# A change to a kernel

A Trainium2 kernel in Tile for eight cores. Each change is traced through the code before it is run; then its result is given, and at the end why.

## The inputs

From the reference program:

~~~python
kernel_name = 'mk_adj_resnorm_d2_adj_128_e95858'
def setup_float32(seed: int = 0):
    np.random.seed(seed)
    _w = jnp.asarray
    def _rec_inputs():
        import jax
        import jax.numpy as jnp
        _gk = jax.random.key(0)
        x = -0.000929 + 1 * jax.random.normal(jax.random.fold_in(_gk, 1), (3327, 128), jnp.float32)
        _w = (1.0 + jnp.arange(3327, dtype=jnp.float32)) ** -0.5
        _w = _w / _w.mean()
        _pij = jnp.clip(0.00480914 * _w[:, None] * _w[None, :], 0.0, 1.0)
        _a = jax.random.uniform(jax.random.fold_in(_gk, 2), (3327, 3327)) < _pij
        _a = jnp.logical_or(_a, jnp.eye(3327, dtype=bool))
        _af = _a.astype(jnp.float32)
        adj = _af
        return x, adj
    x, adj = _rec_inputs()
    def _L0_gnn_setup():
        import jax, jax.numpy as jnp
        import numpy as np
        N = 8192
        D = 128
        EDGE_P = 0.005
        key = jax.random.key(0)
        kx, ka, kb = jax.random.split(key, 3)
        x = jax.random.normal(kx, (N, D), dtype=jnp.float32)
        adj = (jax.random.uniform(ka, (N, N)) < EDGE_P).astype(jnp.float32)
        adj = jnp.maximum(adj, jnp.eye(N, dtype=jnp.float32))
        beta = jax.random.uniform(kb, (1,), dtype=jnp.float32)
        return {'x': x, 'adj': adj, 'beta': beta}
    _L0_gnn_all = _L0_gnn_setup()
    _L0_gnn_in = {k: v for k, v in _L0_gnn_all.items() if k in ('beta', )}
    del _L0_gnn_all
    def _L1_gnn_setup():
        import jax, jax.numpy as jnp
        import numpy as np
        N = 1024
        D = 128
        H = 8
        key = jax.random.key(0)
        ks = jax.random.split(key, 7)
        s = (D * H) ** (-0.5)
        return {'x': jax.random.normal(ks[0], (N, D), dtype=jnp.float32), 'spatial_encoding': jax.random.normal(ks[1], (N, N), dtype=jnp.float32), 'edge_encoding': jax.random.normal(ks[2], (N, N), dtype=jnp.float32), 'Wq': jax.random.normal(ks[3], (D * H, D), dtype=jnp.float32) * s, 'Wk': jax.random.normal(ks[4], (D * H, D), dtype=jnp.float32) * s, 'Wv': jax.random.normal(ks[5], (D * H, D), dtype=jnp.float32) * s, 'Wo': jax.random.normal(ks[6], (D, D * H), dtype=jnp.float32) * s}
    _L1_gnn_all = _L1_gnn_setup()
    _L1_gnn_in = {k: v for k, v in _L1_gnn_all.items() if k in ('Wq', 'Wk', 'Wv', 'Wo', )}
    del _L1_gnn_all
    return {
        "x": x,
        "adj": adj,
        "L0_gnn_beta": _L0_gnn_in["beta"],
        "L1_gnn_Wq": _L1_gnn_in["Wq"],
        "L1_gnn_Wk": _L1_gnn_in["Wk"],
        "L1_gnn_Wv": _L1_gnn_in["Wv"],
        "L1_gnn_Wo": _L1_gnn_in["Wo"],
    }
def setup_inputs():
    return {k: jnp.asarray(v).astype(jnp.bfloat16) for k, v in setup_float32(0).items()}
~~~

## The kernel

This version passes the check below.

~~~python
import concourse.bass as bass
import concourse.tile as tile
from concourse import mybir
from concourse.masks import make_identity
from concourse.kernels.custom_comms.mesh import tile_mesh_allgather_device
N = 3327
NP = 3328
D = 128
H = 8
NT = 26
NBK = 7
BW = 480
WC = [60] * 6 + [56]
XW = NT * 60
HG = 4
GL = 417 * 128
PAD = 144
OTL = PAD + 53376
CH = 416
GROUPS = [list(range(8))]
BF = mybir.dt.bfloat16
F32 = mybir.dt.float32
ACTF = mybir.ActivationFunctionType
ALU = mybir.AluOpType
AX = mybir.AxisListType
PSUM = bass.MemoryType.PSUM
LR = 105
SAFE = 40.0
RT = [(0, 104), (104, 104), (208, 104), (312, 105)]
def input_shard_spec():
    return {}
def kernel(tc, ins, outs):
    nc = tc.nc
    x, adj, beta = ins["x"], ins["adj"], ins["L0_gnn_beta"]
    wq, wk, wv, wo = ins["L1_gnn_Wq"], ins["L1_gnn_Wk"], ins["L1_gnn_Wv"], ins["L1_gnn_Wo"]
    out = outs[0]
    scale = float(D) ** -0.5
    pid = nc.partition_id()
    r416 = pid * 416
    r56 = pid * 56
    row_first = (r416 + 3326) % 3327
    row_last = (r416 + 415) % 3327
    off = 128 - pid * 16
    qkv_d = [nc.dram_tensor(n, [H, GL], BF) for n in ("q_scr", "k_scr", "v_scr")]
    ot_d = nc.dram_tensor("o_scr", [H + 1, OTL], F32)
    shift_d = [nc.dram_tensor(f"shift{g}", [4, NP], BF) for g in range(HG)]
    e_in = [nc.dram_tensor(f"e_own{b}", [128, NT * w], BF) for b, w in enumerate(WC)]
    e_d = [nc.dram_tensor(f"e_all{b}", [8, 128, NT * w], BF) for b, w in enumerate(WC)]
    pools = []
    psum_pools = []
    def mkpool(name, bufs, **kw):
        p = tc.alloc_tile_pool(name=name, bufs=bufs, **kw)
        pools.append(p)
        return p
    persist = mkpool("persist", 1)
    lw = mkpool("lw", 1)
    epool = mkpool("epool", 2)
    qk = mkpool("qk", 2)
    ps_s = tc.alloc_tile_pool(name="ps_s", bufs=2, space=PSUM)
    ps_v = tc.alloc_tile_pool(name="ps_v", bufs=1, space=PSUM)
    pro = tc.alloc_tile_pool(name="pro", bufs=1)
    ident = persist.tile([128, 128], BF, name="ident")
    x1 = persist.tile([128, 4, D], F32, name="x1")
    woT = persist.tile([128, H, D], BF, name="woT")
    fin = persist.tile([128, 4, D], BF, name="fin")
    mhalf = persist.tile([128, 1], F32, name="mhalf")
    eps_l0 = persist.tile([128, 1], F32, name="eps_l0")
    x_nat = persist.tile([128, NT, D], BF, name="x_nat")
    xT = persist.tile([128, NP], BF, name="xT")
    nb = persist.tile([128, NP], F32, name="nb")
    xl = persist.tile([128, 4, D], BF, name="xl")
    xlT = persist.tile([128, 4, 128], BF, name="xlT")
    nl = persist.tile([128, 4], F32, name="nl")
    nl_bg = persist.tile([128, 4], F32, name="nl_bg")
    beta_bc = persist.tile([128, 1], F32, name="beta_bc")
    wT = [persist.tile([128, H, 128], BF, name=f"wT{i}") for i in range(3)]
    bnext = persist.tile([128, D], F32, name="bnext")
    bsend = persist.tile([128, D], F32, name="bsend")
    def load_rows(dst, src, t, eng):
        if t == 0:
            eng.dma_start(out=dst[0:1], in_=src[bass.ds(row_first, 1), :])
            eng.dma_start(out=dst[1:105], in_=src[bass.ds(r416, 104), :])
        elif t < 3:
            eng.dma_start(out=dst[0:105], in_=src[bass.ds(r416 + (104 * t - 1), 105), :])
        else:
            eng.dma_start(out=dst[0:104], in_=src[bass.ds(r416 + 311, 104), :])
            eng.dma_start(out=dst[104:105], in_=src[bass.ds(row_last, 1), :])
    deferred = [False]
    def later(f):
        if deferred[0]:
            return f
        f()
    def ln_a(h, nr):
        st = lw.tile([128, 6], F32, name="ln_st")
        mv = lw.tile([128, 2], F32, name="ln_mv", bufs=2)
        rs = lw.tile([128, 1], F32, name="ln_rs", bufs=2)
        nc.vector.bn_stats(out=st[:nr], in_=h)
        nc.vector.bn_aggr(out=mv[:nr], in_=st[:nr])
        nc.gpsimd.tensor_scalar(out=rs[:nr], in0=mv[:nr, 1:2], scalar1=1e-5, scalar2=None, op0=ALU.add)
        nc.gpsimd.tensor_tensor(out=rs[:nr], in0=rs[:nr], in1=mhalf[:nr], op=ALU.pow)
        return mv, rs
    def ln_b(h, nr, o, ln):
        nc.vector.tensor_scalar(out=o, in0=h, scalar1=ln[0][:nr, 0:1], scalar2=ln[1][:nr], op0=ALU.subtract, op1=ALU.mult)
    def big(name):
        return lw.tile([128, NP], BF, name=name, tag="big", bufs=3)
    def e_rows(b, dst, eng):
        if b < 6:
            eng.dma_start(out=dst[0:60], in_=adj[bass.ds(pid * 60 + BW * b, 60), :])
        else:
            eng.dma_start(out=dst[0:55], in_=adj[bass.ds(r56 + 2880, 55), :])
            eng.dma_start(out=dst[55:56], in_=adj[bass.ds((r56 + 2935) % 3327, 1), :])
    def e_load(b0):
        a = qk.tile([128, NP], BF, name="qT" if b0 == 0 else "kT") if b0 < 4 else big("adj_e") if b0 == 6 else pro.tile([128, NP], BF, name="xsq", tag="xsq")
        nc.gpsimd.memset(a[:, N:NP], 0.0)
        e_rows(b0, a[0:60, 0:N], nc.sync)
        if b0 < 6:
            e_rows(b0 + 1, a[60:120, 0:N], nc.sync)
        return a
    def stile(shape, dt):
        return ps_s.tile(shape, dt, name="s", tag="s")
    def l0_mask_a(adjt, nr, c0, w):
        md = lw.tile([128, CH], F32, name="madd", bufs=2)
        nc.gpsimd.tensor_scalar(out=md[:nr, 0:w], in0=adjt[:nr, c0:c0 + w], scalar1=1e9, scalar2=-1e9,
                                op0=ALU.mult, op1=ALU.add)
        return md
    def l0_mask_b(cs, md, nr, c0, w):
        nc.vector.scalar_tensor_tensor(out=cs[:nr, c0:c0 + w], in0=cs[:nr, c0:c0 + w], scalar=beta_bc[:nr],
                                       in1=md[:nr, 0:w], op0=ALU.mult, op1=ALU.add)
    def l0_softmax(st, nm=8, parts=1, mid=lambda: None):
        nr = st["nr"]
        mx = lw.tile([128, 1], F32, name="mx")
        nc.vector.tensor_reduce(out=mx[:nr], in_=st["mxs"][:nr, 0:nm], op=ALU.max, axis=AX.X, negate=True)
        pr = big("pr")
        nc.gpsimd.memset(pr[:, N:NP], 0.0)
        sm = lw.tile([128, 2], F32, name="sm")
        cuts = [0, N] if parts == 1 else [0, 13 * 128, N]
        for k in range(parts):
            c0, c1 = cuts[k], cuts[k + 1]
            nc.scalar.activation(out=pr[:nr, c0:c1], in_=st["cs"][:nr, c0:c1], func=ACTF.Exp, bias=mx[:nr], scale=1.0,
                                 accum_out=sm[:nr, k:k + 1])
        mid()
        if parts == 2:
            nc.vector.tensor_add(out=sm[:nr, 0:1], in0=sm[:nr, 0:1], in1=sm[:nr, 1:2])
        st["pr"], st["sm"] = pr, sm
        if parts == 2:
            st["prT"] = pro.tile([128, NT, 106], BF, name="prT")
        else:
            st["prT"] = lw.tile([128, NP], F32, name="cs")[:].bitcast(BF)[:, 0:NT * 106].rearrange("p (t n) -> p t n", n=106)
    def l0_tr(st, t0, n, mk):
        nr, n = st["nr"], min(n, NT - t0)
        p = mk([128, n, 128], BF)
        for k in range(n):
            nc.tensor.transpose(p[:, k, :nr], st["pr"][:nr, (t0 + k) * 128:(t0 + k + 1) * 128], ident[:nr, :nr])
        return later(lambda: nc.vector.tensor_copy(out=st["prT"][:, t0:t0 + n, :nr], in_=p[:, 0:n, :nr]))
    def l0_pv(st, t, mk, k0, k1):
        nr = st["nr"]
        if k0 == 0:
            st["po"] = mk([128, 128], F32)
        for k in range(k0, k1):
            nc.tensor.matmul(st["po"][:nr], st["prT"][:, k, :nr], x_nat[:, k, :], start=(k == 0), stop=(k == NT - 1))
    def l0_x(st, t):
        nr = st["nr"]
        rv = lw.tile([128, 1], F32, name="rv")
        nc.vector.reciprocal(out=rv[:nr], in_=st["sm"][:nr, 0:1])
        hh = lw.tile([128, D], F32, name="hh")
        nc.vector.scalar_tensor_tensor(out=hh[:nr], in0=st["po"][:nr], scalar=rv[:nr], in1=xl[:nr, t, :],
                                       op0=ALU.mult, op1=ALU.add)
        st["hh"] = hh
        st["ln"] = ln_a(hh[:nr], nr)
    def l0_y(st, t):
        nr = st["nr"]
        x1b = lw.tile([128, D], BF, name="x1b")
        ln_b(st["hh"][:nr], nr, x1b[:nr], st["ln"])
        ln_b(st["hh"][:nr], nr, x1[:nr, t, :], st["ln"])
        st["x1b"] = x1b
    def l0_x1t(st, mk):
        nr = st["nr"]
        p = mk([128, 128], BF)
        nc.tensor.transpose(p[:, :nr], st["x1b"][:nr], ident[:nr, :nr])
        st["x1T"] = lw.tile([128, 128], BF, name="x1T")
        return later(lambda: nc.vector.tensor_copy(out=st["x1T"][:, :nr], in_=p[:, :nr]))
    def l0_qkv(st, t, i, k, mk, use_act):
        nr, i0 = st["nr"], RT[t][0]
        q0 = 0 if t == 0 else 1
        p = mk([128, 512], F32)
        nc.tensor.matmul(p[:nr], st["x1T"][:, :nr], wT[i][:].rearrange("c h m -> c (h m)")[:, k * 512:(k + 1) * 512],
                         start=True, stop=True)
        def out():
            qs = lw.tile([128, 4, 128], BF, name="qs", bufs=5)
            o = qs[:nr].rearrange("p h m -> p (h m)")
            if use_act:
                nc.scalar.copy(out=o, in_=p[:nr])
            else:
                nc.vector.tensor_copy(out=o, in_=p[:nr])
            nc.sync.dma_start(out=qkv_d[i][4 * k:4 * k + 4, (i0 + q0) * 128:(i0 + nr) * 128].rearrange("h (i m) -> i h m", m=128),
                              in_=qs[q0:nr])
        return later(out)
    def e_make(b0, eng=nc.scalar):
        a = adj_e[b0]
        nbk = 2 if b0 < 6 else 1
        w = WC[b0]
        ech = pro.tile([128, 2 * XW], BF, name="ech", bufs=2)
        ev = ech[:, 0:nbk * NT * w].rearrange("p (b t c) -> p b t c", b=nbk, c=w)
        for t0 in range(0, NT, 8):
            n = min(8, NT - t0)
            tag = "av" if t0 % 16 == 0 else "misc"
            p = ps_v.tile([128, 8, 128], BF, name=tag, tag=tag)
            for k in range(n):
                nc.tensor.transpose(p[:, k, :nbk * w], a[:nbk * w, (t0 + k) * 128:(t0 + k + 1) * 128], ident[:nbk * w, :nbk * w])
            nc.scalar.activation(out=ev[:, :, t0:t0 + n, :].rearrange("p b t c -> p t b c"),
                                 in_=p[:, 0:n, 0:nbk * w].rearrange("p t (b c) -> p t b c", c=w), func=ACTF.Exp, scale=2.0)
        if eng is not None:
            e_put(b0, ech, eng)
        return ech
    def e_put(b0, ech, eng):
        w = WC[b0]
        for b in range(max(b0, 1), min(b0 + 2, NBK)):
            eng.dma_start(out=e_in[b][:, :], in_=ech[:, (b - b0) * NT * w:(b - b0 + 1) * NT * w])
    def e_gather(b):
        tile_mesh_allgather_device(tc, e_d[b][:, :, :], e_in[b][:, :], replica_groups=GROUPS)
    def e_fetch(b):
        e = epool.tile([128, 8 * XW], BF, name="E")
        w = WC[b]
        ev = e[:, 0:8 * NT * w]
        nc.sync.dma_start(out=ev.rearrange("p (r f) -> p r f", r=8), in_=e_d[b][:, :, :].rearrange("r p f -> p r f"))
        return ev.rearrange("p (r t c) -> p t r c", r=8, c=w)
    banks = {}
    def misc(shape, dt):
        if "main" not in banks:
            return ps_v.tile(shape, dt, name="misc", tag="misc")
        return banks["main"].tile(shape, dt, name="misc", tag="misc", offset=6 * 2048)
    def alloc_qk():
        qT = qk.tile([128, NP], BF, name="qT")
        kT = qk.tile([128, NP], BF, name="kT")
        vA = qk.tile([128, NT, 80], BF, name="vA")
        nc.gpsimd.memset(qT[:], 0.0)
        nc.gpsimd.memset(kT[:], 1.0)
        nc.gpsimd.memset(vA[:, :, 64:80], 0.0)
        return {"qT": qT, "kT": kT, "vA": vA}
    def memset_v(h):
        h["vT"] = big("vT")
        nc.gpsimd.memset(h["vT"][:, 0:N], 1.0)
        nc.gpsimd.memset(h["vT"][:, N:NP], 0.0)
    def load_qk(h, hg, engs):
        for i, tl in enumerate((h["qT"], h["kT"], h["vT"])):
            for j in range(4):
                d = hg * 4 + j
                eng = engs[3] if i == 2 and j == 3 else engs[i]
                eng.dma_start(out=tl[32 * j:32 * j + 8, 0:N], in_=qkv_d[i][:, bass.ds(off + d * N, N)])
    def build_v(h, t0, n, mk):
        n = min(n, NT - t0)
        p = mk([128, n, 128], BF)
        for k in range(n):
            nc.tensor.transpose(p[:, k, :], h["vT"][:, (t0 + k) * 128:(t0 + k + 1) * 128], ident[:])
        return later(lambda: nc.vector.tensor_copy(out=h["vA"][:, t0:t0 + n, 0:64].rearrange("p a (j c) -> p a j c", c=16),
                                                   in_=p[:, 0:n, :].rearrange("p a (j c) -> p a j c", c=32)[:, :, :, 0:16]))
    def l0_tasks(t):
        st = {"nr": LR}
        nr = st["nr"]
        def begin():
            st["cs"] = lw.tile([128, NP], F32, name="cs")
            st["mxs"] = lw.tile([128, 8], F32, name="mxs")
            st["adj"] = big("adj_bg")
            load_rows(st["adj"][:, 0:N], adj, t, nc.gpsimd if t == 1 else nc.sync)
        def chunk(c):
            c0, w = c * CH, min(CH, N - c * CH)
            def start():
                cs = st["cs"]
                nc.vector.tensor_scalar(out=cs[:nr, c0:c0 + w], in0=nb[:nr, c0:c0 + w], scalar1=nl_bg[:nr, t:t + 1],
                                        scalar2=1e-7, op0=ALU.mult, op1=ALU.add)
            def rcp(q0):
                cs, qw = st["cs"], min(104, w - q0)
                if q0 == 0:
                    st["md"] = l0_mask_a(st["adj"], nr, c0, w)
                nc.vector.reciprocal(out=cs[:nr, c0 + q0:c0 + q0 + qw], in_=cs[:nr, c0 + q0:c0 + q0 + qw])
            def mult():
                cs = st["cs"]
                p = misc([128, CH], F32)
                nc.tensor.matmul(p[:nr, 0:w], xlT[:, t, :nr], xT[:, c0:c0 + w], start=True, stop=True)
                return lambda: nc.vector.tensor_mul(out=cs[:nr, c0:c0 + w], in0=p[:nr, 0:w], in1=cs[:nr, c0:c0 + w])
            def mask():
                l0_mask_b(st["cs"], st["md"], nr, c0, w)
            def cmax():
                nc.vector.tensor_reduce(out=st["mxs"][:nr, c:c + 1], in_=st["cs"][:nr, c0:c0 + w], op=ALU.max, axis=AX.X)
            return ([(0.35, start)] + [(0.72, lambda q0=q0: rcp(q0)) for q0 in range(0, w, 104)] +
                    [(0.5, mult), (0.56, mask), (0.5, cmax)])
        tasks = [(0.1, begin)]
        for c in range(8):
            tasks += chunk(c)
        tasks += [(1.0, lambda: l0_softmax(st))]
        tasks += [(1.0, lambda t0=t0: l0_tr(st, t0, 4, misc)) for t0 in range(0, NT, 4)]
        tasks += [(0.5, lambda k0=k0: l0_pv(st, t, misc, k0, min(k0 + 4, NT))) for k0 in range(0, NT, 4)]
        tasks += [(0.9, lambda: l0_x(st, t)), (0.8, lambda: l0_y(st, t)), (1.0, lambda: l0_x1t(st, misc))]
        tasks += [(1.0, lambda i=i, k=k: l0_qkv(st, t, i, k, misc, False)) for k in range(2) for i in range(3)]
        return tasks
    def score_bound():
        mw = pro.tile([128, 2], F32, name="mw")
        for i in range(2):
            w2 = pro.tile([128, 8, D], BF, name="w2")
            rs = pro.tile([128, 8], F32, name="rs")
            nc.vector.tensor_mul(out=w2[:], in0=wn[i][:], in1=wn[i][:])
            nc.vector.tensor_reduce(out=rs[:], in_=w2[:], op=ALU.add, axis=AX.X)
            nc.vector.tensor_reduce(out=mw[:, i:i + 1], in_=rs[:], op=ALU.max, axis=AX.X)
        mwb = pro.tile([128, 2], BF, name="mwb")
        nc.vector.tensor_copy(out=mwb[:], in_=mw[:])
        p = misc([1, 2, 128], BF)
        for i in range(2):
            nc.tensor.transpose(p[:, i, :], mwb[:, i:i + 1], ident[:])
        mx2 = pro.tile([1, 2], F32, name="mx2")
        nc.vector.tensor_reduce(out=mx2[:], in_=p[:], op=ALU.max, axis=AX.X)
        fl = persist.tile([1, 1], mybir.dt.int32, name="flag")
        nc.vector.tensor_mul(out=mx2[:, 0:1], in0=mx2[:, 0:1], in1=mx2[:, 1:2])
        nc.vector.tensor_scalar(out=fl[:], in0=mx2[:, 0:1], scalar1=(SAFE / (H * D ** 0.5)) ** 2, scalar2=None, op0=ALU.is_gt)
        return fl
    def row_shift(h, hg):
        d0 = hg * 4
        def rows(n0):
            qn = lw.tile([128, 128], BF, name="f_q")
            for j in range(4):
                nc.sync.dma_start(out=qn[32 * j:32 * j + 8], in_=qkv_d[0][:, bass.ds(off + ((d0 + j) * N + n0), 128)])
            mxs = lw.tile([128, 4, 8], F32, name="f_mx")
            for c in range(8):
                w = min(CH, N - c * CH)
                a = lw.tile([128, CH], BF, name="f_adj")
                nc.sync.dma_start(out=a[:, 0:w], in_=adj[bass.ds(n0, 128), c * CH:c * CH + w])
                a2 = lw.tile([128, CH], F32, name="madd", bufs=2)
                nc.vector.tensor_scalar(out=a2[:, 0:w], in0=a[:, 0:w], scalar1=2.0, scalar2=None, op0=ALU.mult)
                for j in range(4):
                    p = misc([128, 512], F32)
                    nc.tensor.matmul(p[:, 0:w], qn[32 * j:32 * j + 8, :], h["kT"][32 * j:32 * j + 8, c * CH:c * CH + w],
                                     start=True, stop=True)
                    sc = lw.tile([128, CH], F32, name="madd", bufs=2)
                    nc.vector.scalar_tensor_tensor(out=sc[:, 0:w], in0=p[:, 0:w], scalar=scale, in1=a2[:, 0:w],
                                                   op0=ALU.mult, op1=ALU.add)
                    nc.vector.tensor_reduce(out=mxs[:, j, c:c + 1], in_=sc[:, 0:w], op=ALU.max, axis=AX.X)
            mx = lw.tile([128, 4], F32, name="f_m")
            nc.vector.tensor_reduce(out=mx[:], in_=mxs[:], op=ALU.max, axis=AX.X)
            mb = lw.tile([128, 4], BF, name="f_mb")
            nc.vector.tensor_scalar(out=mb[:], in0=mx[:], scalar1=-1.0 / scale, scalar2=None, op0=ALU.mult)
            p = misc([4, 128], BF)
            nc.tensor.transpose(p[:], mb[:], ident[:])
            mt = lw.tile([4, 128], BF, name="f_t")
            nc.vector.tensor_copy(out=mt[:], in_=p[:])
            nc.sync.dma_start(out=shift_d[hg][:, bass.ds(n0, 128)], in_=mt[:])
        with tc.If(flag != 0):
            with tc.For_i(0, 25 * 128, 128) as n0:
                rows(n0)
            rows(N - 128)
            for j in range(4):
                nc.sync.dma_start(out=h["qT"][32 * j + 8:32 * j + 9, 0:N], in_=shift_d[hg][j:j + 1, 0:N])
    prologue = tc.manual_schedule()
    prologue.__enter__()
    nc.scalar.preload_act_table_set("sqrt_and_others")
    nc.vector.memset(x_nat[:, NT - 1, :], 0.0)
    nc.vector.memset(xl[:], 0.0)
    ones_bf = pro.tile([128, 128], BF, name="ones_bf")
    nc.vector.memset(ones_bf[:], 1.0)
    nc.sync.dma_start(out=x_nat[:, 0:13, :], in_=x[0:1664, :].rearrange("(t p) c -> p t c", p=128))
    nc.scalar.dma_start(out=x_nat[:, 13:25, :], in_=x[1664:3200, :].rearrange("(t p) c -> p t c", p=128))
    nc.sync.dma_start(out=x_nat[0:127, 25, :], in_=x[3200:3327, :])
    load_rows(xl[:, 0, :], x, 0, nc.scalar)
    beta_sb = pro.tile([1, 1], BF, name="beta_sb")
    nc.scalar.dma_start(out=beta_sb[:], in_=beta[:].unsqueeze(0))
    make_identity(nc, ident[:])
    adj_e = {0: e_load(0)}
    adj_l0 = big("adj_l0")
    load_rows(adj_l0[:, 0:N], adj, 0, nc.scalar)
    nc.gpsimd.memset(mhalf[:], -0.5)
    nc.gpsimd.memset(eps_l0[:], 1e-7)
    half = persist.tile([128, 1], F32, name="half")
    nc.gpsimd.memset(half[:], 0.5)
    for t in range(1, 4):
        load_rows(xl[:, t, :], x, t, nc.gpsimd)
    adj_e[2] = e_load(2)
    wn = []
    for i, wsrc in enumerate((wq, wk, wv)):
        wt = pro.tile([128, 8, D], BF, name=f"w_nat{i}")
        nc.sync.dma_start(out=wt[:], in_=wsrc[:, :].rearrange("(b p) c -> p b c", p=128))
        wn.append(wt)
    wo_nat = pro.tile([128, 1024], BF, name="wo_nat")
    nc.sync.dma_start(out=wo_nat[:], in_=wo[:, :])
    md0 = epool.tile([128, 8 * XW], BF, name="E")[:, 0:2 * NP].bitcast(F32)
    for c0 in range(0, N, 3 * CH):
        w3 = min(3 * CH, N - c0)
        nc.gpsimd.tensor_scalar(out=md0[:LR, c0:c0 + w3], in0=adj_l0[:LR, c0:c0 + w3], scalar1=1e9, scalar2=-1e9,
                                op0=ALU.mult, op1=ALU.add)
    xsq = pro.tile([128, NP], BF, name="xsq", tag="xsq")
    for t0 in (0, 13):
        p = stile([128, 13, 128], BF)
        for k in range(13):
            nc.tensor.transpose(p[:, k, :], x_nat[:, t0 + k, :], ident[:])
        src = p[:].rearrange("p a b -> p (a b)")
        nc.vector.tensor_copy(out=xT[:, t0 * 128:(t0 + 13) * 128], in_=src)
        nc.scalar.activation(out=xsq[:, t0 * 128:(t0 + 13) * 128], in_=src, func=ACTF.Square)
    nl2 = persist.tile([128, 4], F32, name="nl2")
    sqj = pro.tile([128, 128], F32, name="sqj")
    def local_norms(t0, t1):
        for t in range(t0, t1):
            nc.scalar.activation(out=sqj[:], in_=xl[:, t, :], func=ACTF.Square, accum_out=nl2[:, t:t + 1])
    def local_pow(t0, t1):
        nc.gpsimd.tensor_tensor(out=nl[:, t0:t1], in0=nl2[:, t0:t1], in1=half[:].to_broadcast([128, t1 - t0]), op=ALU.pow)
    def local_t(t0, t1):
        p = misc([128, t1 - t0, 128], BF)
        for t in range(t0, t1):
            nc.tensor.transpose(p[:, t - t0, :], xl[:, t, :], ident[:])
        nc.vector.tensor_copy(out=xlT[:, t0:t1, :], in_=p[:])
    local_norms(0, 1)
    local_pow(0, 1)
    hd = alloc_qk()
    nc.gpsimd.memset(fin[:], 0.0)
    nc.gpsimd.memset(bnext[:], 0.0)
    nc.gpsimd.memset(bsend[:], 0.0)
    zpad = pro.tile([H + 1, PAD], F32, name="zpad")
    nc.gpsimd.memset(zpad[:], 1.0)
    nc.gpsimd.memset(zpad[0:H], 0.0)
    nc.gpsimd.dma_start(out=ot_d[:, 0:PAD], in_=zpad[:])
    nc.gpsimd.dma_start(out=ot_d[:, PAD + 16 * N:OTL], in_=zpad[:])
    local_t(0, 1)
    for c0 in range(0, NP, 1536):
        w = min(1536, NP - c0)
        p = stile([128, 3, 512], F32)
        for k in range(0, w, 512):
            ww = min(512, w - k)
            nc.tensor.matmul(p[:, k // 512, 0:ww], ones_bf[:], xsq[:, c0 + k:c0 + k + ww], start=True, stop=True)
        nc.scalar.activation(out=nb[:, c0:c0 + w], in_=p[:].rearrange("p a b -> p (a b)")[:, 0:w], func=ACTF.Sqrt)
    nc.scalar.preload_act_table_set("natural_log_exp_and_others")
    adj_e[4] = e_load(4)
    pb = misc([128, 1], F32)
    nc.tensor.matmul(pb[:], ones_bf[0:1, :], beta_sb[:], start=True, stop=True)
    nc.vector.tensor_copy(out=beta_bc[:], in_=pb[:])
    nr = LR
    cs0 = lw.tile([128, NP], F32, name="cs")
    st0 = {"nr": LR, "cs": cs0, "mxs": lw.tile([128, 8], F32, name="mxs")}
    for c0 in range(0, N, 3 * CH):
        w3 = min(3 * CH, N - c0)
        nc.scalar.activation(out=cs0[:nr, c0:c0 + w3], in_=nb[:nr, c0:c0 + w3], func=ACTF.Ln, scale=nl[:nr, 0:1], bias=eps_l0[:nr])
        nc.scalar.activation(out=cs0[:nr, c0:c0 + w3], in_=cs0[:nr, c0:c0 + w3], func=ACTF.Exp, scale=-1.0)
    def scores0(ci):
        c0 = ci * 3 * CH
        w3 = min(3 * CH, N - c0)
        p = stile([128, 3, 512], F32)
        for k in range(0, w3, CH):
            ww = min(CH, w3 - k)
            nc.tensor.matmul(p[:nr, k // CH, 0:ww], xlT[:, 0, :nr], xT[:, c0 + k:c0 + k + ww], start=True, stop=True)
        for k in range(0, w3, CH):
            ww = min(CH, w3 - k)
            nc.vector.scalar_tensor_tensor(out=cs0[:nr, c0 + k:c0 + k + ww], in0=p[:nr, k // CH, 0:ww], scalar=beta_bc[:nr],
                                           in1=cs0[:nr, c0 + k:c0 + k + ww], op0=ALU.mult, op1=ALU.mult)
        eng = nc.gpsimd if ci == 1 else nc.vector
        eng.tensor_tensor(out=cs0[:nr, c0:c0 + w3], in0=cs0[:nr, c0:c0 + w3], in1=md0[:nr, c0:c0 + w3], op=ALU.add)
    def max0(ci):
        c0 = ci * 3 * CH
        w3 = min(3 * CH, N - c0)
        nc.vector.tensor_reduce(out=st0["mxs"][:nr, ci:ci + 1], in_=cs0[:nr, c0:c0 + w3], op=ALU.max, axis=AX.X)
    scores0(0)
    scores0(1)
    max0(0)
    own0 = e_make(0)
    e0 = epool.tile([128, 8 * XW], BF, name="E")
    tile_mesh_allgather_device(tc, e0[:].rearrange("p (r f) -> p r f", r=8), own0[:, 0:XW], "R p f -> S p R f",
                               replica_groups=GROUPS)
    e_cur = e0[:].rearrange("p (r t c) -> p t r c", r=8, c=60)
    scores0(2)
    max0(2)
    max0(1)
    local_norms(1, 4)
    e_make(2)
    def weight_t(i, tag, copy):
        p = ps_v.tile([128, 8, 128], BF, name=tag, tag=tag)
        for b in range(8):
            nc.tensor.transpose(p[:, b, :], wn[i][:, b, :], ident[:])
        copy(out=wT[i][:].rearrange("c h m -> c m h"), in_=p[:].rearrange("c b (q h) -> c (b q) h", h=H))
    def mid0():
        weight_t(0, "misc", nc.vector.tensor_copy)
        weight_t(1, "av", nc.vector.tensor_copy)
    l0_softmax(st0, 3, 2, mid0)
    adj_e[6] = e_load(6)
    for t0 in (0, 13):
        l0_tr(st0, t0, 13, stile)
    weight_t(2, "misc", nc.scalar.copy)
    l0_pv(st0, 0, stile, 0, NT)
    own4 = e_make(4, None)
    memset_v(hd)
    l0_x(st0, 0)
    l0_y(st0, 0)
    l0_x1t(st0, stile)
    mks = [stile, stile, misc, lambda sh, dt: ps_v.tile(sh, dt, name="av", tag="av")]
    for i in range(3):
        for k in range(2):
            l0_qkv(st0, 0, i, k, mks[(2 * i + k) % 4], k == 0)
    own6 = e_make(6, None)
    load_qk(hd, 0, (nc.sync, nc.scalar, nc.gpsimd, nc.gpsimd))
    e_put(4, own4, nc.sync)
    e_put(6, own6, nc.sync)
    bg_first = l0_tasks(1)
    bg_first.pop(0)[1]()
    flag = nc.values_load(score_bound()[0:1, 0:1], min_val=0, max_val=1)
    row_shift(hd, 0)
    local_t(1, 4)
    local_pow(1, 4)
    p = misc([128, 8, 128], BF)
    for h in range(H):
        nc.tensor.transpose(p[:, h, :], wo_nat[:].rearrange("o (m h) -> o h m", h=H)[:, h, :], ident[:])
    nc.vector.tensor_copy(out=woT[:], in_=p[:])
    nc.vector.tensor_copy(out=nl_bg[:], in_=nl[:])
    e_gather(1)
    nc.gpsimd.dma_start(out=e_d[0][:, :, :].rearrange("r p f -> p r f"), in_=e0[:].rearrange("p (r f) -> p r f", r=8))
    heads = {0: hd}
    prologue.__exit__(None, None, None)
    pro.release()
    ps_v.release()
    ps_s.release()
    ps_m = mkpool("ps_m", 1, space=PSUM, reuse_waits="tile")
    banks["main"] = ps_m
    work = mkpool("work", 5, reuse_waits="tile")
    small = mkpool("small", 1, reuse_waits="tile")
    def finish_tasks(t):
        i0, nr = RT[t]
        st = {}
        def load():
            st["orow"] = big("orow")[:].bitcast(F32)[:, 0:(H + 1) * 128].rearrange("p (h m) -> p h m", m=128)
            nc.sync.dma_start(out=st["orow"][:nr],
                              in_=ot_d[:, bass.ds(PAD - off + i0 * 128, nr * 128)].rearrange("h (i m) -> i h m", m=128))
        def recip():
            st["rec"] = small.tile([128, 128], F32, name="rec")
            nc.vector.reciprocal(out=st["rec"][:nr], in_=st["orow"][:nr, H, :])
        def norm(h0):
            if h0 == 0:
                st["on"] = small.tile([128, H, 128], BF, name="on")
            nc.vector.tensor_mul(out=st["on"][:nr, h0:h0 + 4], in0=st["orow"][:nr, h0:h0 + 4, :],
                                 in1=st["rec"][:nr].unsqueeze(1).to_broadcast([nr, 4, 128]))
        def trans(h0):
            if h0 == 0:
                st["tr"] = misc([128, 8, 128], BF)
                st["oT"] = small.tile([128, H, 128], BF, name="oT")
            p = st["tr"]
            for h in range(h0, h0 + 4):
                nc.tensor.transpose(p[:, h, :nr], st["on"][:nr, h, :], ident[:nr, :nr])
            if h0:
                return later(lambda: nc.vector.tensor_copy(out=st["oT"][:, :, :nr], in_=p[:, :, :nr]))
        def proj(h0):
            if h0 == 0:
                st["py"] = misc([128, D], F32)
            py = st["py"]
            for h in range(h0, h0 + 4):
                nc.tensor.matmul(py[:nr], st["oT"][:, h, :nr], woT[:, h, :], start=(h == 0), stop=(h == H - 1))
            def add():
                hh = st["hh"] = small.tile([128, D], F32, name="hh2")
                if t == 0:
                    nc.vector.tensor_copy(out=bsend[0:1, :], in_=py[0:1])
                nc.vector.tensor_add(out=hh[:nr], in0=py[:nr], in1=x1[:nr, t, :])
                st["ln"] = ln_a(hh[:nr], nr)
            if h0:
                return later(add)
        def done():
            ln_b(st["hh"][:nr], nr, fin[:nr, t, :], st["ln"])
        def swap():
            bevery = big("bevery")[:].bitcast(F32)[:, 0:8 * D].rearrange("p (r c) -> p r c", r=8)
            tile_mesh_allgather_device(tc, bevery, bsend[:], "R p f -> S p R f", replica_groups=GROUPS)
            nc.gpsimd.dma_start(out=bnext[104:105, :], in_=bevery[0:1, bass.ds((pid + 1) % 8, 1), :])
        if t == 3:
            nc.vector.tensor_add(out=x1[:nr, 3, :], in0=x1[:nr, 3, :], in1=bnext[:nr])
        tasks = [(1.0, load), (0.87, recip), (0.6, lambda: norm(0)), (0.6, lambda: norm(4)), (0.5, lambda: trans(0)), (1.0, lambda: trans(4)), (0.5, lambda: proj(0)), (1.0, lambda: proj(4)), (0.4, done)]
        return tasks + [(0.3, swap)] if t == 0 else tasks
    def store_rows(ts):
        nt = len(ts)
        every = big("every")[:, 0:8 * nt * D]
        tile_mesh_allgather_device(tc, every.rearrange("p (r f) -> p r f", r=8),
                                   fin[:, ts[0]:ts[0] + nt, :].rearrange("p a b -> p (a b)"),
                                   "R p f -> S p R f", replica_groups=GROUPS)
        ev = every.rearrange("p (r t c) -> p r t c", r=8, c=D)
        o7 = out[0:2912, :].rearrange("(r i) o -> i r o", i=416)
        for k, t in enumerate(ts):
            i0, nr = RT[t]
            p0 = 1 if t == 0 else 0
            g0 = i0 + p0 - 1
            eng = nc.sync
            eng.dma_start(out=o7[g0:g0 + nr - p0], in_=ev[p0:nr, 0:7, k, :])
            nr7 = nr if t < 3 else 104
            (eng if nt > 1 else nc.scalar).dma_start(out=out[2912 + g0:2912 + g0 + nr7 - p0, :], in_=ev[p0:nr7, 7, k, :])
    paired = []
    for t0 in range(0, 24, 3):
        for j in range(4):
            paired.append([(t0 + q, (j + q) % 4) for q in range(3)])
    paired += [[(24, 0), (24, 1), (24, 2)], [(25, 0), (25, 1), (25, 2)], [(24, 3), (25, 3)]]
    order = [(t, j) for t in range(NT) for j in range(4)]
    alone = [[], []]
    for k in range(2):
        c = 0
        while c < len(order):
            n = (4, 3)[(len(alone[k]) + k) % 2]
            alone[k].append(order[c:c + n])
            c += n
    NPAIR = len(order)
    NG = len(paired)
    def marks(groups):
        seq = [p for g in groups for p in g]
        heads_at = [[i for i, p in enumerate(seq) if p[1] == j] for j in range(4)]
        return [(i == heads_at[p[1]][0], i == heads_at[p[1]][-1]) for i, p in enumerate(seq)]
    marks_of = {id(g): marks(g) for g in (paired, alone[0], alone[1])}
    units = [(hg, b) for hg in range(HG) for b in range(NBK)]
    pend = []
    def emit_av(item, av):
        hg, b, pr, pairs, base, mk = item
        vA = heads[hg]["vA"]
        for k, (t, j) in enumerate(pairs):
            nc.tensor.matmul(av[32 * j:32 * j + 32, 0:8 * WC[b]], vA[:, t, 16 * j:16 * j + 32], pr[:, k, :],
                             start=mk[base + k][0], stop=mk[base + k][1])
        if base + len(pairs) == NPAIR:
            osb = small.tile([128, BW], F32, name="osb", bufs=2)
            nw = min(BW, N - b * BW)
            nc.vector.tensor_copy(out=osb[:, 0:nw], in_=av[:, 0:nw])
            for j in range(4):
                c0 = PAD + (hg * 4 + j) * N + b * BW
                eng = nc.sync if j % 2 else nc.scalar if (hg, b) == (HG - 1, NBK - 1) else nc.gpsimd
                eng.dma_start(out=ot_d[:, c0:c0 + nw], in_=osb[32 * j:32 * j + 9, 0:nw])
    deferred[0] = True
    with tc.manual_schedule(engines={mybir.EngineType.PE, mybir.EngineType.DVE}):
        held = []
        purse, rest = [0.0, 0.0], [0]
        def side(tasks, steps):
            purse[:] = [0.0, sum(c for c, _ in tasks) / steps]
            return tasks
        def run(tasks):
            purse[0] += purse[1]
            rest[0] -= 1
            if held:
                held.pop()()
                rest[0] = 1 if last else 2
            elif rest[0] > 0:
                pass
            elif tasks and purse[0] >= tasks[0][0]:
                c, task = tasks.pop(0)
                purse[0] -= c
                r = task()
                if r:
                    held.append(r)
        bg = []
        av, turn = None, 0
        for ui, (hg, b) in enumerate(units):
            w = 8 * WC[b]
            if b == 0:
                fl = finish_tasks(hg - 1) if hg > 0 else []
                if hg == 3:
                    bg = side([(1.5, lambda: None)] + fl + [(1.0, lambda: store_rows([0, 1, 2]))], 30)
                else:
                    bg = side([(1.5, lambda: None)] + fl + (l0_tasks(hg + 1) if hg else bg_first), 6 * NG - 4)
            e_next = None
            if hg == 0 and b + 2 < NBK:
                e_gather(b + 2)
            h = heads[hg]
            last = hg + 1 < HG and b == NBK - 1
            base = gi = phase = 0
            groups = paired if bg or held or last else alone[turn]
            for pairs in groups:
                if gi == 2 and ui + 1 < len(units):
                    e_next = e_fetch(units[ui + 1][1])
                n = len(pairs)
                nbank, off_b = (3, 3) if groups is paired else (4 - turn, 4)
                s = ps_m.tile([128, nbank, 512], F32, name=f"score{turn}_{off_b}", offset=off_b * 2048 * turn)
                turn = 1 - turn
                for k, (t, j) in enumerate(pairs):
                    nc.tensor.matmul(s[:, k, 0:w], h["kT"][32 * j:32 * j + 9, t * 128:(t + 1) * 128],
                                     h["qT"][32 * j:32 * j + 9, b * BW:b * BW + w], start=True, stop=True)
                if gi == 1:
                    while pend and pend[0][:2] != (hg, b):
                        emit_av(pend.pop(0), av)
                    if ui == 0:
                        deferred[0] = False
                        for t0 in range(0, NT, 8):
                            build_v(hd, t0, 8, misc if t0 % 16 else
                                    lambda sh, dt: ps_m.tile(sh, dt, name="av", tag="av", offset=7 * 2048))
                        deferred[0] = True
                elif gi % 2 == 1:
                    if gi == 3:
                        av = ps_m.tile([128, 512], F32, name="av", tag="av", offset=7 * 2048)
                    while len(pend) > 1:
                        emit_av(pend.pop(0), av)
                pe = work.tile([128, 4, BW], BF, name="pe", bufs=3)
                nc.scalar.activation(out=pe[:, 0:n, 0:w], in_=s[:, 0:n, 0:w], func=ACTF.Exp, scale=scale)
                pm = work.tile([128, 4, BW], BF, name="pm")
                k0 = 0
                while k0 < n:
                    t = pairs[k0][0]
                    same = [k for k in range(k0, n) if pairs[k][0] == t]
                    if len(same) > 1 or k0 == n - 1:
                        k1 = k0 + len(same)
                        ev = e_cur[:, t].unsqueeze(1).to_broadcast([128, k1 - k0, 8, w // 8])
                    else:
                        k1 = k0 + 1
                        while k1 < n and pairs[k1][0] == pairs[k1 - 1][0] + 1:
                            k1 += 1
                        k1 = n if k1 == n and n > 2 and groups is paired or k1 == n and pairs[-1][0] - t == n - 1 - k0 else k0 + 1
                        ev = e_cur[:, t:t + k1 - k0]
                    def cut(tl):
                        return tl[:, k0:k1, 0:w].rearrange("p t (r c) -> p t r c", r=8)
                    nc.vector.tensor_mul(out=cut(pm), in0=cut(pe), in1=ev)
                    k0 = k1
                pend.append((hg, b, pm[:, :, 0:w], pairs, base, marks_of[id(groups)]))
                base += n
                gi += 1
                run(bg)
                if last and phase == 0 and not bg and not held:
                    heads[hg + 1] = alloc_qk()
                    memset_v(heads[hg + 1])
                    load_qk(heads[hg + 1], hg + 1, (nc.sync, nc.gpsimd, nc.sync, nc.gpsimd))
                    phase = gi
                elif last and phase and gi == phase + 7:
                    row_shift(heads[hg + 1], hg + 1)
                    bg = side([(0.5, lambda t0=t0: build_v(heads[units[ui + 1][0]], t0, 4, misc)) for t0 in range(0, NT, 4)],
                              NG - gi - 4)
            if last:
                assert phase and gi > phase + 14 and not bg and not held, (gi, phase, len(bg))
            e_cur = e_next
        while pend:
            emit_av(pend.pop(0), av)
        deferred[0] = False
        for _, f in finish_tasks(3):
            f()
    store_rows([3])
    for pool in reversed(pools):
        pool.release()
~~~

## The check

Each version is built for the chip and then run in the instruction-level simulator with its race detector on. The run must end, and the outputs must be finite and agree with the reference within bounds. A version can fail by a data race, a semaphore race, a deadlock, NaN or inf, wrong values, a read of memory that it has not written, or a refusal by the build. The simulator fills memory that was never written with NaN and refuses most reads of bytes that still belong to an earlier tile. Tile gives a tile its slot at its first write; tiles of one tag take their slots in the order in which the code first writes them, while other ready work may be reordered; a deadlock over slots is found when the kernel is built. The race detector takes semaphore waits and drains, with what follows from them, as order. Queue order serves between TensorE's matmuls and transposes, except in the row-tile case below; on another engine it does not order a compute instruction's write after an earlier compute instruction's read, whatever the distance. It also counts as data races, when nothing orders them, two engines on one PSUM bank and 32-partition quadrant, reads included; two matmuls from different row tiles of one tiling mode into one bank and quadrant; and two Pool instructions in which different Q7 cores both read or both write the same 16 partitions, the cores being counted from each operand's start partition. A wait on an engine's compute instruction covers its earlier compute instructions. Most reads of SBUF or PSUM bytes last written under another tensor's name are refused, padding included.

## Change 1, to the kernel above

~~~diff
--- before.py
+++ after.py
@@ -247,6 +247,8 @@
                 d = hg * 4 + j
                 eng = engs[3] if i == 2 and j == 3 else engs[i]
                 eng.dma_start(out=tl[32 * j:32 * j + 8, 0:N], in_=qkv_d[i][:, bass.ds(off + d * N, N)])
+    def load_qk0(i, tl, j, eng):
+        eng.dma_start(out=tl[32 * j:32 * j + 8, 0:N], in_=qkv_d[i][:, bass.ds(off + j * N, N)])
     def build_v(h, t0, n, mk):
         n = min(n, NT - t0)
         p = mk([128, n, 128], BF)
@@ -293,16 +295,14 @@
         tasks += [(0.9, lambda: l0_x(st, t)), (0.8, lambda: l0_y(st, t)), (1.0, lambda: l0_x1t(st, misc))]
         tasks += [(1.0, lambda i=i, k=k: l0_qkv(st, t, i, k, misc, False)) for k in range(2) for i in range(3)]
         return tasks
+    def bound_squares():
+        for i in range(2):
+            nc.gpsimd.tensor_mul(out=w2[i][:], in0=wn[i][:], in1=wn[i][:])
+    def bound_rows():
+        for i in range(2):
+            nc.vector.tensor_reduce(out=rsum[:, 8 * i:8 * i + 8], in_=w2[i][:], op=ALU.add, axis=AX.X)
     def score_bound():
-        mw = pro.tile([128, 2], F32, name="mw")
-        for i in range(2):
-            w2 = pro.tile([128, 8, D], BF, name="w2")
-            rs = pro.tile([128, 8], F32, name="rs")
-            nc.vector.tensor_mul(out=w2[:], in0=wn[i][:], in1=wn[i][:])
-            nc.vector.tensor_reduce(out=rs[:], in_=w2[:], op=ALU.add, axis=AX.X)
-            nc.vector.tensor_reduce(out=mw[:, i:i + 1], in_=rs[:], op=ALU.max, axis=AX.X)
-        mwb = pro.tile([128, 2], BF, name="mwb")
-        nc.vector.tensor_copy(out=mwb[:], in_=mw[:])
+        nc.vector.tensor_reduce(out=mwb[:], in_=rsum[:].rearrange("p (i b) -> p i b", i=2), op=ALU.max, axis=AX.X)
         p = misc([1, 2, 128], BF)
         for i in range(2):
             nc.tensor.transpose(p[:, i, :], mwb[:, i:i + 1], ident[:])
@@ -407,14 +407,9 @@
     local_norms(0, 1)
     local_pow(0, 1)
     hd = alloc_qk()
-    nc.gpsimd.memset(fin[:], 0.0)
-    nc.gpsimd.memset(bnext[:], 0.0)
-    nc.gpsimd.memset(bsend[:], 0.0)
-    zpad = pro.tile([H + 1, PAD], F32, name="zpad")
-    nc.gpsimd.memset(zpad[:], 1.0)
-    nc.gpsimd.memset(zpad[0:H], 0.0)
-    nc.gpsimd.dma_start(out=ot_d[:, 0:PAD], in_=zpad[:])
-    nc.gpsimd.dma_start(out=ot_d[:, PAD + 16 * N:OTL], in_=zpad[:])
+    w2 = [pro.tile([128, 8, D], BF, name=f"w2{i}") for i in range(2)]
+    rsum = pro.tile([128, 16], F32, name="rsum")
+    mwb = pro.tile([128, 2], BF, name="mwb")
     local_t(0, 1)
     for c0 in range(0, NP, 1536):
         w = min(1536, NP - c0)
@@ -446,56 +441,54 @@
             ww = min(CH, w3 - k)
             nc.vector.scalar_tensor_tensor(out=cs0[:nr, c0 + k:c0 + k + ww], in0=p[:nr, k // CH, 0:ww], scalar=beta_bc[:nr],
                                            in1=cs0[:nr, c0 + k:c0 + k + ww], op0=ALU.mult, op1=ALU.mult)
-        eng = nc.gpsimd if ci == 1 else nc.vector
+        eng = nc.gpsimd if ci < 2 else nc.vector
         eng.tensor_tensor(out=cs0[:nr, c0:c0 + w3], in0=cs0[:nr, c0:c0 + w3], in1=md0[:nr, c0:c0 + w3], op=ALU.add)
     def max0(ci):
         c0 = ci * 3 * CH
         w3 = min(3 * CH, N - c0)
         nc.vector.tensor_reduce(out=st0["mxs"][:nr, ci:ci + 1], in_=cs0[:nr, c0:c0 + w3], op=ALU.max, axis=AX.X)
-    scores0(0)
-    scores0(1)
-    max0(0)
-    own0 = e_make(0)
-    e0 = epool.tile([128, 8 * XW], BF, name="E")
-    tile_mesh_allgather_device(tc, e0[:].rearrange("p (r f) -> p r f", r=8), own0[:, 0:XW], "R p f -> S p R f",
-                               replica_groups=GROUPS)
-    e_cur = e0[:].rearrange("p (r t c) -> p t r c", r=8, c=60)
-    scores0(2)
-    max0(2)
-    max0(1)
-    local_norms(1, 4)
-    e_make(2)
     def weight_t(i, tag, copy):
         p = ps_v.tile([128, 8, 128], BF, name=tag, tag=tag)
         for b in range(8):
             nc.tensor.transpose(p[:, b, :], wn[i][:, b, :], ident[:])
         copy(out=wT[i][:].rearrange("c h m -> c m h"), in_=p[:].rearrange("c b (q h) -> c (b q) h", h=H))
+    scores0(0)
+    scores0(1)
+    own0 = e_make(0, None)
+    scores0(2)
+    e_put(0, own0, nc.sync)
+    max0(0)
+    max0(2)
+    max0(1)
+    bound_squares()
+    e0 = epool.tile([128, 8 * XW], BF, name="E")
+    tile_mesh_allgather_device(tc, e0[:].rearrange("p (r f) -> p r f", r=8), own0[:, 0:XW], "R p f -> S p R f",
+                               replica_groups=GROUPS)
+    e_cur = e0[:].rearrange("p (r t c) -> p t r c", r=8, c=60)
+    local_norms(1, 4)
+    weight_t(0, "misc", nc.scalar.copy)
     def mid0():
-        weight_t(0, "misc", nc.vector.tensor_copy)
         weight_t(1, "av", nc.vector.tensor_copy)
+    def av_bank(shape, dt):
+        return ps_v.tile(shape, dt, name="av", tag="av")
     l0_softmax(st0, 3, 2, mid0)
     adj_e[6] = e_load(6)
-    for t0 in (0, 13):
-        l0_tr(st0, t0, 13, stile)
+    l0_tr(st0, 0, 13, stile)
+    l0_pv(st0, 0, av_bank, 0, 13)
+    l0_tr(st0, 13, 13, stile)
+    l0_pv(st0, 0, av_bank, 13, NT)
     weight_t(2, "misc", nc.scalar.copy)
-    l0_pv(st0, 0, stile, 0, NT)
-    own4 = e_make(4, None)
-    memset_v(hd)
+    bound_rows()
     l0_x(st0, 0)
+    own2 = e_make(2, None)
     l0_y(st0, 0)
     l0_x1t(st0, stile)
-    mks = [stile, stile, misc, lambda sh, dt: ps_v.tile(sh, dt, name="av", tag="av")]
+    memset_v(hd)
+    mks = [stile, stile, misc, av_bank]
     for i in range(3):
         for k in range(2):
             l0_qkv(st0, 0, i, k, mks[(2 * i + k) % 4], k == 0)
-    own6 = e_make(6, None)
-    load_qk(hd, 0, (nc.sync, nc.scalar, nc.gpsimd, nc.gpsimd))
-    e_put(4, own4, nc.sync)
-    e_put(6, own6, nc.sync)
-    bg_first = l0_tasks(1)
-    bg_first.pop(0)[1]()
-    flag = nc.values_load(score_bound()[0:1, 0:1], min_val=0, max_val=1)
-    row_shift(hd, 0)
+    fl0 = score_bound()
     local_t(1, 4)
     local_pow(1, 4)
     p = misc([128, 8, 128], BF)
@@ -503,8 +496,30 @@
         nc.tensor.transpose(p[:, h, :], wo_nat[:].rearrange("o (m h) -> o h m", h=H)[:, h, :], ident[:])
     nc.vector.tensor_copy(out=woT[:], in_=p[:])
     nc.vector.tensor_copy(out=nl_bg[:], in_=nl[:])
+    own4 = e_make(4, None)
+    own6 = e_make(6, None)
+    for j in range(4):
+        load_qk0(0, hd["qT"], j, nc.sync if j < 3 else nc.gpsimd)
+        load_qk0(1, hd["kT"], j, nc.scalar if j < 3 else nc.gpsimd)
+    for j in range(4):
+        load_qk0(2, hd["vT"], j, nc.gpsimd)
+    e_put(2, own2, nc.sync)
+    e_put(4, own4, nc.sync)
+    e_put(6, own6, nc.sync)
+    bg_first = l0_tasks(1)
+    bg_first.pop(0)[1]()
+    nc.gpsimd.memset(fin[:], 0.0)
+    nc.gpsimd.memset(bnext[:], 0.0)
+    nc.gpsimd.memset(bsend[:], 0.0)
+    zpad = pro.tile([H + 1, PAD], F32, name="zpad")
+    nc.gpsimd.memset(zpad[:], 1.0)
+    nc.gpsimd.memset(zpad[0:H], 0.0)
+    nc.gpsimd.dma_start(out=ot_d[:, 0:PAD], in_=zpad[:])
+    nc.gpsimd.dma_start(out=ot_d[:, PAD + 16 * N:OTL], in_=zpad[:])
     e_gather(1)
     nc.gpsimd.dma_start(out=e_d[0][:, :, :].rearrange("r p f -> p r f"), in_=e0[:].rearrange("p (r f) -> p r f", r=8))
+    flag = nc.values_load(fl0[0:1, 0:1], min_val=0, max_val=1)
+    row_shift(hd, 0)
     heads = {0: hd}
     prologue.__exit__(None, None, None)
     pro.release()
@@ -644,7 +659,8 @@
                 if hg == 3:
                     bg = side([(1.5, lambda: None)] + fl + [(1.0, lambda: store_rows([0, 1, 2]))], 30)
                 else:
-                    bg = side([(1.5, lambda: None)] + fl + (l0_tasks(hg + 1) if hg else bg_first), 6 * NG - 4)
+                    first = fl + l0_tasks(hg + 1) if hg else [(0.5, lambda t0=t0: build_v(hd, t0, 4, misc)) for t0 in range(0, NT, 4)] + bg_first
+                    bg = side(([(1.5, lambda: None)] if hg else []) + first, 6 * NG - 4)
             e_next = None
             if hg == 0 and b + 2 < NBK:
                 e_gather(b + 2)
@@ -665,12 +681,6 @@
                 if gi == 1:
                     while pend and pend[0][:2] != (hg, b):
                         emit_av(pend.pop(0), av)
-                    if ui == 0:
-                        deferred[0] = False
-                        for t0 in range(0, NT, 8):
-                            build_v(hd, t0, 8, misc if t0 % 16 else
-                                    lambda sh, dt: ps_m.tile(sh, dt, name="av", tag="av", offset=7 * 2048))
-                        deferred[0] = True
                 elif gi % 2 == 1:
                     if gi == 3:
                         av = ps_m.tile([128, 512], F32, name="av", tag="av", offset=7 * 2048)
~~~

### Trace

1. Hunks in order.
 - `load_qk0`: one-row-block loads from `qkv_d` into `qT`/`kT`/`vT`.
 - `score_bound` splits into `bound_squares` (Pool), `bound_rows` (DVE) and a max reduce straight into bf16 `mwb`.
 - The `fin`/`bnext`/`bsend`/`zpad` fills leave the early prologue; `w2` (two tiles), `rsum`, `mwb` come from `pro`.
 - `scores0`: the adds for ci 0 and 1 go to Pool. `e_make(0, None)`, `e_put(0)`, the allgather, `weight_t(0)` and the maxima are reordered.
 - `l0_tr`/`l0_pv` are interleaved, with `po` in tag `av`. `own2`, `own4`, `own6` are made later and put later (tag `ech`, 2 slots).
 - The fills, `values_load` and `row_shift` move to the prologue's end.
 - Main loop: `build_v(hd)` becomes seven side tasks; the block at `gi == 1` goes.

2. `load_qk0`: `tl[32 * j:32 * j + 8, 0:N]` from `off + j * N`. With j=3 and off=128 the end is 128+4*3327=13436. Tile 0 of `l0_qkv` writes 105*128=13440 elements, so all reads lie in written data. `memset_v` and `alloc_qk` fill the destinations first, and the DMAs follow those writes in the tracked order.

3. Bound chain. `wn` is loaded before `bound_squares`; `w2[i]` is wholly written; `rsum[:, 8*i:8*i+8]` for i=0,1 fills all 16 columns; the view `(i b)` with b=8 reduces to [128,2], the shape of `mwb`. All operands are SBUF, as Pool needs. Is the bf16 output of `tensor_reduce` a refused low-precision accumulation? The op is `ALU.max`, which accumulates nothing and selects one value; the add reduction keeps its F32 `rsum`. The builder's check is not printed, so a small doubt stays.

4. Space, in bytes per partition, rounding small tiles to 32: `persist` 41472; `lw` 19968+13312+3328+5120+2496+352=44576; `epool` 2*24960=49920; `qk` 2*17472=34944. `pro`: ones 256, beta 32, weights 8192, `xsq` 6656, `sqj` 512, `zpad` 576, `prT` 5536, `ech` 12480, `w2` 4096, small 128, giving 38464. The sum is 209376 against about 208 KiB, the usable figure the Trainium skill's page "SBUF — State Buffer" gives. It fits by about 3,450.

5. Moved fills: `fin` and `bsend` are first read in the main loop, `bnext` after it, and `ot_d` padding is read by `finish_tasks`. The writes still precede these, under the same names.

6. `scores0(0)` add on Pool: `cs0` and `md0` are F32 SBUF, both from partition 0. `max0(0)` reads `cs0` afterwards on DVE, a tracked dependency. `e_put(0, own0)` covers `range(max(0,1), 2)`, that is b=1 into `e_in[1]`, and `e_gather(1)` comes later. The allgather reads `own0[:, 0:XW]` directly.

7. PSUM in the interleave. `ps_s` uses 2*3 banks, `misc` and `av` one each. `po` takes `av` after `weight_t(1, "av")` is copied out. The first `l0_pv` has k 0..12 with start at 0; the second has 13..25 with stop at 25. Could anything clear its accumulate bits between? The matmuls between are the second `l0_tr` (an `s` slot), and `weight_t(2, "misc")` follows; both target other banks. `e_make(2)` asks for `av` only after `l0_x` has been traced as reader of `po`. PE waits for DVE's `prT` copy, and DVE does not wait on later PE work.

8. `ech` slots. `own0` takes slot A, `own2` slot B, `own4` A again after `e_put(0)` and the allgather. `own6` needs B, whose last reader is `e_put(2, own2, nc.sync)`, written after `e_make(6, None)`. Is that a cycle? ACT stops at the first activation of `own6` until the SP transfer ends. SP before that transfer holds the `qkv_d` stores and three `load_qk0(0, ...)`; these need the `l0_qkv` copies, which ACT and DVE issue before `own6`, and the Pool memset of `qT`. Nothing there needs ACT past `own6`, nor PE past its transposes; the `kT` loads on ACT do come after `own6`, yet `e_put(2)` does not read `kT`. Taken queue by queue the graph has no cycle. If the manual schedule fixed one global order over all engines, `own6` would wait on an instruction behind it. The argument `engines={PE, DVE}` elsewhere points to order per engine, but the printed lines do not settle it.

9. `big` (3 slots) first writes: `adj_l0`, `pr`, `adj_e`, `vT`, `adj_bg`. `vT` follows the `md0` reads of `adj_l0`; `adj_bg` follows the `pr` transposes. The background `pr` follows `e_make(6)`, long finished. `vT` living into the main loop therefore blocks nobody.

10. `build_v` as side work: does a product read `vA` early? Costs: background 8*4.79+20.2=58.52, plus 3.5 is 62.02, over 6*35-4=206 steps: 0.301 a group.
 - gi 0: purse 0.30, nothing. gi 1: 0.60, `build_v(0)`, copy held. gi 2: copy of t 0..3 emitted, `rest` 2.
 - gi 3: products of groups 0,1 are emitted before `run`; they use t 0..2, present. gi 4: `build_v(4)`; gi 5: copy of t 4..7.
 - gi 7: groups 4,5 use t 3..5, present. gi 7/8: t 8..11. gi 11: groups 8,9 use t 6..8, present.
 - Each three groups give four tiles, while four groups consume three. Last: `build_v(24)` at gi 19, copy at 20; t=24 is first scored at gi 32.
 The columns 64:80 come from `alloc_qk`. `misc` is bank 6, scores use banks 0..5, `av` bank 7.

11. Does the first background still end before the asserting unit? Minimum slots: 8*10 for chunks, 52 after, 21 for `build_v`: 153 of 210. The purse governs, so the last task falls near group 206 and its held copy one later. The `assert` keeps its margin in unit b=6.

12. `flag` and `row_shift`: `fl0` sits in `persist`, written once; `values_load` reads it later. The three loads of `qT`, `kT`, `vT` and the gather are traced before the `If`. `mx2` and the `misc` bank are finished by then.

13. Weighing: no unwritten read, bank conflict or unordered pair was found. The riskiest new access is the early read of `vA`, closed by `held.pop()()` at gi 2, before `emit_av` at gi 3. The remaining doubts are the `ech` slot that waits on a later-written put, which would be a build deadlock, and the bf16 max reduce. The forecast is a pass.

Verdict before the run: it passes the check (chance of passing: 68 in 100).

### Result

The version passed the check.

## Why change 1 passed

A near version read memory that it had not written, or went out of bounds:

~~~text
concourse.bass_interp.WorkerFailure: Worker process crashed during simulation: 2 (exit code 1), 3 (exit code 1), 4 (exit code 1), 6 (exit code 1), 7 (exit code 1), 8 (exit code 1)
Worker 2 raised RuntimeError: Attempt to read data for sbuf tensor vA_229 (id: 41) accessed memory that's uninitialized
(The other workers' errors are in this exception's `raised`, and on stderr.)
~~~

From that version to this one:

~~~diff
--- before.py
+++ after.py
@@ -661,5 +661,5 @@
                 else:
                     first = fl + l0_tasks(hg + 1) if hg else [(0.5, lambda t0=t0: build_v(hd, t0, 4, misc)) for t0 in range(0, NT, 4)] + bg_first
-                    bg = side([(0.6 if hg == 0 else 1.5, lambda: None)] + first, 6 * NG - 4)
+                    bg = side(([(1.5, lambda: None)] if hg else []) + first, 6 * NG - 4)
             e_next = None
             if hg == 0 and b + 2 < NBK:
~~~

The side tasks now build `vA`, so the first copy must be traced before the first product reads it.

At `gi == 3`, `while len(pend) > 1` emits groups 0 and 1, which read `vA[:, t, 16 * j:16 * j + 32]` for t 0 to 2. That happens before `run(bg)` of the same group. The memset in `alloc_qk` fills only columns 64:80, so columns 0:64 must already be copied.

For the first head group this version puts no filler in front. The tasks cost 62.02 over 206 steps, about 0.301 a group. The purse is 0.301 at gi 0 and 0.602 at gi 1, so `build_v(hd, 0, 4, misc)` runs at gi 1. `held.pop()()` writes tiles 0 to 3 at gi 2, one group early.

The near version puts a filler of 0.6 in front, and the rate becomes 62.62/206, about 0.304. At gi 1 the purse of 0.608 pays only for the filler. `build_v` waits for gi 3, after the products of groups 0 and 1 were emitted, and its copy comes at gi 4. This matches the message, "sbuf tensor vA_229 ... accessed memory that's uninitialized".

The rule comes from the code and the message: Tile orders a read only after writes already traced. Later builds, every third group, stay ahead.

On a chip. No chip run of this version is shown, and a pass in the simulator leaves that open.

The trace in hindsight. The forecast was right. Step 10 decided it: the build at gi 1, the copy at gi 2 and the products at gi 3 before `run` recount correctly, and the near version, whose copy comes two groups later, shows that such a delay breaks it. The result settles two open doubts: step 8's, that `own6` waiting on the later-written `e_put(2, own2, nc.sync)` is no deadlock at build; and step 3's, that the max reduce into bf16 `mwb` is accepted. It also bears out step 4's finding that the pools fit. Step 8 rested partly on how the manual schedule orders engines, which the printed lines do not state.

To carry over. When a build step moves from a fixed place into tasks paced by a budget, run the budget by hand for the first groups, and check that the copy is traced before the first consumer, within the group's own order of emission too.
